# A change to a kernel

A Trainium2 kernel in Tile for eight cores. Each change is traced through the code before it is run; then its result is given, and at the end why.

## The inputs

From the reference program:

~~~python
kernel_name = 'mk_seq_preln_d2_jaxref_r8_d79041'
~~~

The reference program's inputs, by name, type and shape, before any split over the cores:

~~~text
L0_attn_x: bfloat16 [1, 2048, 128]
L0_attn_Wq: bfloat16 [128, 128]
L0_attn_Wk: bfloat16 [128, 128]
L0_attn_Wv: bfloat16 [128, 128]
L0_attn_Wo: bfloat16 [128, 128]
L0_ffn_router_w: bfloat16 [8, 128]
L0_ffn_gate_w: bfloat16 [8, 352, 128]
L0_ffn_up_w: bfloat16 [8, 352, 128]
L0_ffn_down_w: bfloat16 [8, 128, 352]
L1_attn_w_qkv: bfloat16 [128, 3072]
L1_attn_w_conv: bfloat16 [16, 1, 13, 1]
L1_attn_w_fc: bfloat16 [1024, 128]
L1_attn_b_fc: bfloat16 [128]
L1_ffn_gate_w: bfloat16 [8, 128]
L1_ffn_wg: bfloat16 [8, 64, 128]
L1_ffn_wu: bfloat16 [8, 64, 128]
L1_ffn_wd: bfloat16 [8, 128, 64]
L1_ffn_sg: bfloat16 [64, 128]
L1_ffn_su: bfloat16 [64, 128]
L1_ffn_sd: bfloat16 [128, 64]
~~~

## The kernel

This version passes the check below. Parts that the changes do not touch are left out, as marked.

~~~python
import numpy as np
import ml_dtypes
import concourse.bass as bass
from concourse import mybir
BF = mybir.dt.bfloat16
FH = mybir.dt.float16
F32 = mybir.dt.float32
ACT = mybir.ActivationFunctionType
ALU = mybir.AluOpType
AX = mybir.AxisListType
LNEXP = "natural_log_exp_and_others"
GROUPS = [list(range(8))]
CORES = ("core_a", "core_b", "hbm")
NEG = -30000.0
def input_shard_spec():
    return {
        "L0_ffn_gate_w": (CORES, None, None),
        "L0_ffn_up_w": (CORES, None, None),
        "L0_ffn_down_w": (CORES, None, None),
        "L1_attn_w_fc": (CORES, None),
        "L1_ffn_wg": (CORES, None, None),
        "L1_ffn_wu": (CORES, None, None),
        "L1_ffn_wd": (CORES, None, None),
    }
def _slopes():
    return np.power(2.0, -8.0 * np.linspace(0.0, 1.0, 16)).astype(np.float32)
# ... lines 27 to 34 left out
    hi = al.astype(b).astype(np.float32)
    mid = (al - hi).astype(b).astype(np.float32)
    lo = (al - hi - mid).astype(b).astype(np.float32)
# ... lines 38 to 43 left out
    win = np.concatenate([np.where(k >= q, 2.0, 0.0), np.where(k < q, 2.0, 0.0)], axis=1)
# ... lines 45 to 65 left out
def kernel(tc, ins, outs):
    nc = tc.nc
    out = outs[0]
    V, S, G, T = nc.vector, nc.scalar, nc.gpsimd, nc.tensor
# ... lines 70 to 74 left out
    vpad = nc.dram_tensor("vpad_scratch", [2368], FH)
    ET = mybir.EngineType
    with tc.sbuf_pool(name="sb", bufs=1) as sb, tc.psum_pool(name="ps", bufs=1) as pp, tc.manual_schedule(
        engines={ET.PE, ET.Activation, ET.DVE, ET.Pool}
    ):
        def ps(shape, dt=F32, tag="ps", bufs=6, name="pst"):
            return pp.tile(shape, dt, tag=tag, bufs=bufs, name=name)
        def acc(shape, dt=F32, name="acc"):
            return pp.tile(shape, dt, tag="acc", bufs=2, name=name)
        def st(shape, dt, name):
            return sb.tile(shape, dt, name=name)
        def rt(shape, dt, tag, bufs):
            return sb.tile(shape, dt, name=tag, tag=tag, bufs=bufs)
        def mm(o, l, r, start=True, stop=True):
            T.matmul(o, lhsT=l, rhs=r, start=start, stop=stop, skip_group_check=True)
# ... lines 90 to 97 left out
        S.dma_start(out=cb[:], in_=cb_d[:, :])
# ... lines 99 to 113 left out
        win = chh[:, 0:256].rearrange("p (a b) -> p a b", a=2)
# ... lines 115 to 145 left out
        ident = st([128, 128], BF, "ident")
# ... lines 147 to 161 left out
        qp = qk[:, :, 0:16, :]
# ... lines 163 to 165 left out
        vaug = st([128, 3, 16, 17], FH, "vaug")
# ... lines 167 to 222 left out
        ) as cc:
            def allgather(k, dst, src):
                inc = cc.remote_dma_broadcast_einops(dst[:], src[:], remote_sem=cc.sems[k], repeat="R p f -> S p R f")
                cc.wait_inc(cc.sems[k], inc, acquire=[dst[:]])
            def run(tasks):
                for t in tasks:
                    t()
            def warm(n, t=None):
                w_ = ps([128, 512], name="warm") if t is None else t
                w2 = w_[:] if len(w_.shape) == 2 else w_[:].rearrange("p a b -> p (a b)")
                for _ in range(n):
                    mm(w2, ident[:, 0 : w_.shape[0]], zer[:, 0 : w2.shape[1]])
            qkvT = st([128, 3, 128], BF, "qkvT")
            fown = st([128, 2, 128], FH, "fown")
# ... lines 237 to 243 left out
            def b_gu_t(t, n):
                tp = ps([128, 352], BF, name="tp")
                for j in range(4):
                    T.transpose(tp[:, 88 * j : 88 * j + 88], t[:, j, :], ident[0:88, 0:88])
                bt[n] = tp
            def b_gu_c(n, o):
                S.copy(wa_own[:, o : o + 352], bt[n][:])
            def b_down_t():
                tp = ps([128, 3, 128], BF, name="tp")
                for j in range(3):
                    m = 96 if j == 2 else 128
                    T.transpose(tp[0:m, j, :], down_own[:, 128 * j : 128 * j + m], ident[:])
                bt["d"] = tp
            def b_down_c():
                tp = bt["d"]
                S.copy(wa_own[:, 704:960], tp[:, 0:2, :].rearrange("p a b -> p (a b)"))
                S.copy(wa_own[0:96, 960:1088], tp[0:96, 2, :])
                allgather(0, wa, wa_own)
            def b_qkvT():
                tp = ps([128, 4, 128], BF, name="tp")
                for i in range(3):
                    T.transpose(tp[:, i, :], qkvw[:, i, :], ident[:])
                T.transpose(tp[:, 3, :], wl0[:, 3, :], ident[:])
                S.copy(qkvT[:], tp[:, 0:3, :])
                S.copy(woT[:], tp[:, 3, :])
            def b_m():
                for hp in range(2):
                    m_ps = ps([128, 256], name="m_ps")
                    r = slice(64 * hp, 64 * hp + 64)
                    mm(m_ps[:, 0:128], qkvT[r, 0, :], qkvT[r, 1, :], start=True)
                    mm(m_ps[:, 128:256], qkvT[r, 1, :], qkvT[r, 0, :], start=False)
                    S.activation(wb_own[:, 256 * hp : 256 * hp + 256], m_ps[:], ACT.Copy, scale=0.125)
                allgather(1, wb, wb_own)
            def b_f():
                for hp in range(2):
                    f_ps = ps([128, 128], name="f_ps")
                    r = slice(64 * hp, 64 * hp + 64)
                    mm(f_ps[:], qkvT[r, 2, :], wfc[r, :])
                    S.copy(fown[:, hp, :], f_ps[:])
            def b_wc():
                tp = ps([128, 4, 128], BF, name="tp")
                T.transpose(tp[:, 0, :], f1w[:], ident[:])
                T.transpose(tp[:, 1, :], shw[:], ident[:])
                T.transpose(tp[0:64, 2, :], wds[:, 0, :], ident[:])
                T.transpose(tp[64:128, 2, :], wds[:, 0, :], ident[:])
                T.transpose(tp[0:64, 3, :], wds[:, 1, :], ident[:])
                f1T = st([128, 256], BF, "f1T")
                S.copy(f1T[:], tp[:, 0:2, :].rearrange("p a b -> p (a b)"))
                S.copy(wc_own[:, 128:256], tp[:, 2, :])
                S.copy(shT[0:64, 1, :], tp[0:64, 3, :])
                bt["f1T"] = f1T
            def b_wc2():
                f1T = bt["f1T"]
                c_ps = ps([128, 256], name="cen_ps")
                mm(c_ps[:], cen, f1T[:])
                S.copy(wc_own[:, 0:128], c_ps[:, 0:128])
                S.copy(shT[:, 0, :], c_ps[:, 128:256])
                allgather(2, wc, wc_own)
            def b_rw():
                tp = ps([128, 16], BF, name="tp")
                T.transpose(tp[:], rw[:], ident[0:16, 0:16])
                S.copy(rwb[:], tp[:])
            def b_rw2():
                c_ps = ps([128, 16], name="rw_ps")
                mm(c_ps[:], cen, rwb[:])
                S.copy(rwT[:], c_ps[:])
                o_ps = ps([128, 8], name="wr_ps")
                mm(o_ps[:], wof[:], rwT[:, 0:8])
                S.copy(wr0[:], o_ps[:])
                S.copy(xTf[:], xTb[:, 0:2, :].rearrange("p a b -> p (a b)"))
            def b_th():
                th_ps = ps([128, 16, 12], name="th_ps")
                mm(th_ps[:, :, 0:6], rselh[:, 0:128], band[0:16, :, 128:134])
                mm(th_ps[:, :, 6:12], rselh[:, 128:256], band[0:16, :, 122:128])
                for g in range(4):
                    S.copy(th[32 * g : 32 * g + 32, 4 * g : 4 * g + 4, :], th_ps[32 * g : 32 * g + 32, 4 * g : 4 * g + 4, :])
            def ln_stats(a, name):
                mv = st([128, 2], F32, name + "_mv")
                bs = st([128, 6], F32, name + "_bs")
                V.bn_stats(bs[:], a)
                V.bn_aggr(mv[:], bs[:])
                ve = st([128, 1], F32, name + "_ve")
                V.tensor_scalar(ve[:], mv[:, 1:2], 1e-5, None, op0=ALU.add)
                rstd = st([128, 1], F32, name + "_rstd")
                G.tensor_tensor(rstd[:], ve[:], mhalf[:], op=ALU.pow)
                return mv, rstd
            warm(6)
            G.tensor_copy(wof[:], wl0[:, 3, :])
            w_ps = ps([128, 384], BF, name="w_ps")
            for i in range(3):
                T.transpose(w_ps[:, 128 * i : 128 * i + 128], wl0[:, i, :], ident[:])
            wT = st([128, 384], BF, "wT")
            V.tensor_copy(wT[:], w_ps[:])
# ... lines 337 to 341 left out
            for c in range(3):
                T.transpose(x_ps[:, c, :], x3[:, c, :], ident[:])
            xTb = st([128, 3, 128], BF, "xTb")
            V.tensor_copy(xTb[:], x_ps[:])
            wcl = st([128, 384], BF, "wcl")
            V.tensor_tensor(wcl[:], wc_ps[:], wch[:], op=ALU.subtract)
            mv0 = st([128, 3, 2], F32, "mv0")
            for c in range(3):
# ... lines 350 to 353 left out
            V.tensor_scalar(thr[:], mv0[:, :, 1], 1e-5, 1e-12, op0=ALU.add, op1=ALU.mult)
            V.tensor_scalar(qk[:, 2, 16:32, 28], qk[:, 2, 16:32, 24], vt[:, 1:2], None, op0=ALU.mult)
            r_pss = []
            for c in range(3):
                r_ps = ps([128, 48, 8], name="r_ps")
                r_pss.append(r_ps)
            for w_, st_ in ((wch, True), (wcl, False)):
                for c in range(3):
                    mm(r_pss[c][:].rearrange("p a b -> p (a b)"), xTb[:, c, :], w_[:], start=st_, stop=not st_)
            kT = st([128, 4, 3, 128], BF, "kT")
            qT1 = st([128, 2, 4, 128], BF, "qT1")
            qT2 = st([128, 2, 4, 128], BF, "qT2")
            sq, ss, sc, qh = [st([128, 3, 32, 8], F32, "sq"), st([128, 3, 32], F32, "ss"), st([128, 3, 32], F32, "sc"), st([128, 3, 32, 8], F32, "qh")]
            def tr4(src, dst, eng):
                tp = ps([128, 4, 128], BF, name="tp")
                for g in range(4):
                    T.transpose(tp[:, g, :], src[:, 4 * g : 4 * g + 4, :], ident[:])
                (S.copy if eng is S else V.tensor_copy)(dst, tp[:])
            warm(4)
            b_gu_t(gown, "g")
            b_gu_t(uown, "u")
            warm(3)
            for c in range(3):
                S.activation(sq[:, c], r_pss[c][:, 0:32, :], ACT.Square)
            b_gu_c("g", 0)
            b_gu_c("u", 352)
            b_down_t()
            warm(4)
            for c in range(3):
                V.tensor_reduce(ss[:, c], sq[:, c], axis=AX.X, op=ALU.add)
                V.tensor_scalar(ss[:, c], ss[:, c], thr[:, c : c + 1], None, op0=ALU.max)
            for c in range(3):
                S.activation(sc[:, c], ss[:, c], ACT.Ln)
                S.activation(sc[:, c], sc[:, c], ACT.Exp, scale=-0.5)
                V.tensor_tensor(qh[:, c], r_pss[c][:, 0:32, :], sc[:, c].unsqueeze(2).broadcast_to((128, 32, 8)), op=ALU.mult)
            ln0 = st([128, 3], F32, "ln0")
            rstd0 = st([128, 3], F32, "rstd0")
            for c in range(3):
                S.copy(qk[:, c, :, 0:8], qh[:, c])
                G.tensor_copy(kp[:, c, :, 8:16], qk[:, c, 16:32, 0:8])
                if c < 2:
                    G.tensor_copy(qp[:, c, :, 16:24], qk[:, c, 0:16, 0:8])
                V.tensor_tensor(kp[:, c, :, 16:24], qh[:, c, 16:32, :], kp[:, c, :, 0:8], op=ALU.subtract)
                if c < 2:
                    V.tensor_tensor(qp[:, c, :, 8:16], qh[:, c, 0:16, :], qp[:, c, :, 0:8], op=ALU.subtract)
            S.activation(ln0[:], mv0[:, :, 1], ACT.Ln, bias=epsc[:])
            S.activation(rstd0[:], ln0[:], ACT.Exp, scale=-0.5)
            b_down_c()
            tr4(kp[:, 0], kT[:, :, 0, :], S)
            tr4(qp[:, 0], qT1[:, 0], V)
            tr4(kp[:, 1], kT[:, :, 1, :], V)
            for c in range(3):
                S.activation(vaug[:, c, :, 0:8], r_pss[c][:, 32:48, :], ACT.Copy, scale=rstd0[:, c : c + 1])
            nm = st([128, 2, 16], F32, "nm")
            mts = {}
            def max_mm(c, g2, hp):
                tiles = mts[c, g2, hp] = []
                for hh in (2 * hp, 2 * hp + 1):
                    s_ps = ps([128, 2, 160], name="s_ps")
                    edge = bass.AP(tensor=s_ps[:].tensor, offset=s_ps[:].offset, ap=[s_ps[:].ap[0], [160, 2], [128, 2], [1, 32]])
                    mm(edge, ident[:], msk64.unsqueeze(1).broadcast_to((128, 2, 2, 32)), stop=False)
                    tiles.append((hh, s_ps))
                for gi in range(2):
                    g = 2 * g2 + gi
                    for I in range(4):
                        for hh, s_ps in tiles:
                            r = slice(32 * hh, 32 * hh + 32)
                            keys = kT[r, g, c : c + 2, :].rearrange("p a b -> p (a b)")
                            T.matmul(
                                s_ps[32 * I : 32 * I + 32, gi, :], lhsT=qT1[r, c, g, 32 * I : 32 * I + 32], rhs=keys[:, 32 * I : 32 * I + 160],
                                start=False, stop=(gi == 1), skip_group_check=True, tile_position=(32 * hh, 32 * I),
                            )
            def max_red(c, g2, hp):
                for hh, s_ps in mts[c, g2, hp]:
                    h0 = 8 * g2 + hh
                    V.tensor_reduce(nm[:, c, h0 : h0 + 5 : 4], s_ps[:], axis=AX.X, op=ALU.max, negate=True)
            def max_fin(c):
                V.tensor_copy(qp[:, c, :, 24], nm[:, c, :])
                V.tensor_tensor(qp[:, c, :, 29], nm[:, c, :], qp[:, c, :, 24], op=ALU.subtract)
            o_pss = [acc([128, 16, 17], name=f"o_ps{c}") for c in range(2)]
            pend = []
            def st_pair(c, g2, hp, engs=None):
                tiles = []
                late = g2 == 1 or hp == 1
                for hh in (2 * hp, 2 * hp + 1):
                    s_ps = ps([128, 2, 2, 128], name="st_ps")
                    if not late:
                        mm(s_ps[:], ident[:], tri.unsqueeze(1).broadcast_to((128, 2, 2, 128)), stop=False)
                    tiles.append((hh, s_ps))
                for gi in range(2):
                    g = 2 * g2 + gi
                    for seg in range(2):
                        for hh, s_ps in tiles:
                            r = slice(32 * hh, 32 * hh + 32)
                            mm(s_ps[:, gi, seg, :], kT[r, g, c + seg, :], qT2[r, c, g, :], start=(late and gi == 0 and seg == 0), stop=(gi == 1))
                for k, (hh, s_ps) in enumerate(tiles):
                    pT = rt([128, 2, 2, 128], FH, "pT", 6)
                    if late:
                        pe = rt([128, 2, 2, 128], FH, "pe", 3) if g2 == 1 else rt([128, 2, 2, 128], F32, "pe32", 3)
                        S.activation(pe[:], s_ps[:], ACT.Exp)
                    else:
                        S.activation(pT[:], s_ps[:], ACT.Exp)
                    eng = (engs or (G, V))[k] if g2 == 1 else G
                    if not late:
                        pass
                    elif eng is G:
                        G.affine_select(out=pT[:, :, 0, :], in_=pe[:, :, 0, :], pattern=[[0, 2], [-1, 128]], compare_op=ALU.is_ge, fill=0.0, base=0, channel_multiplier=1)
                        G.affine_select(out=pT[:, :, 1, :], in_=pe[:, :, 1, :], pattern=[[0, 2], [1, 128]], compare_op=ALU.is_ge, fill=0.0, base=-1, channel_multiplier=-1)
                    else:
                        V.tensor_tensor(pT[:], pe[:], win.unsqueeze(1).broadcast_to((128, 2, 2, 128)), op=ALU.min)
                    pend.append((c, g2, hh, pT))
            seen = set()
            def pv(n):
                for _ in range(n):
                    c, g2, hh, pT = pend.pop(0)
                    for gi in range(2):
                        h = 4 * (2 * g2 + gi) + hh
                        for seg in range(2):
                            mm(o_pss[c][:, h, :], pT[:, gi, seg, :], vaug[:, c + seg, h, :], start=c not in seen, stop=True)
                            seen.add(c)
            max_mm(0, 0, 0)
            max_red(0, 0, 0)
            max_mm(0, 0, 1)
            for c in range(3):
                V.scalar_tensor_tensor(vaug[:, c, :, 8:16], in0=r_pss[c][:, 32:48, :], scalar=rstd0[:, c : c + 1], in1=vaug[:, c, :, 0:8], op0=ALU.mult, op1=ALU.subtract)
            max_red(0, 0, 1)
            b_qkvT()
            max_mm(0, 1, 0)
            tr4(kp[:, 2], kT[:, :, 2, :], S)
            max_red(0, 1, 0)
            max_mm(0, 1, 1)
            tr4(qp[:, 1], qT1[:, 1], S)
            b_m()
            max_red(0, 1, 1)
            max_fin(0)
            max_mm(1, 0, 0)
            max_red(1, 0, 0)
            tr4(qp[:, 0], qT2[:, 0], V)
            b_wc()
            max_mm(1, 0, 1)
            max_red(1, 0, 1)
            st_pair(0, 0, 0)
            b_rw()
            max_mm(1, 1, 0)
            max_red(1, 1, 0)
            st_pair(0, 0, 1)
            max_mm(1, 1, 1)
            max_red(1, 1, 1)
            max_fin(1)
            st_pair(0, 1, 0)
            pv(2)
            tr4(qp[:, 1], qT2[:, 1], V)
            b_wc2()
            st_pair(0, 1, 1)
            st_pair(1, 0, 0)
            pv(4)
            b_rw2()
            st_pair(1, 0, 1)
            pv(2)
            b_f()
            x1 = st([128, 2, 128], F32, "x1")
            xn2 = st([128, 2, 128], BF, "xn2")
            xb = st([128, 2, 128], BF, "xb")
            msk = st([128, 2, 8], BF, "msk")
            def post(c):
                o_ps = o_pss[c]
                cs = slice(128 * c, 128 * c + 128)
                rden = st([128, 16], F32, f"rden{c}")
                V.reciprocal(rden[:], o_ps[:, :, 16])
                oh = st([128, 16, 8], F32, f"oh{c}")
                S.copy(oh[:], o_ps[:, :, 0:8])
                of = st([128, 16, 8], F32, f"of{c}")
                V.tensor_tensor(of[:], oh[:], o_ps[:, :, 8:16], op=ALU.add)
                V.tensor_tensor(of[:], of[:], rden[:].unsqueeze(2).broadcast_to((128, 16, 8)), op=ALU.mult)
                yield
                oT_ps = ps([128, 128], name="oT_ps")
                warm(12, oT_ps)
                T.transpose(oT_ps[:], of[:].rearrange("p a b -> p (a b)"), identf[:])
                oT = st([128, 128], F32, f"oT{c}")
                V.tensor_copy(oT[:], oT_ps[:])
                yield
                l_ps = ps([128, 8], name="l_ps")
                mm(l_ps[:], xTf[:, cs], rwT[:, 0:8], stop=False)
                a_ps = ps([128, 128], name="a_ps")
                warm(4, a_ps)
                mm(a_ps[:], oT[:], woT[:])
                mm(l_ps[:], oT[:], wr0[:], start=False)
                V.tensor_tensor(x1[:, c, :], a_ps[:], x3[:, c, :], op=ALU.add)
                mv, rstd = ln_stats(x1[:, c, :], f"ln2{c}")
                lmax = st([128, 1], F32, f"lmax{c}")
                V.tensor_reduce(lmax[:], l_ps[:], axis=AX.X, op=ALU.max)
                V.tensor_scalar(msk[:, c, :], l_ps[:], lmax[:], None, op0=ALU.is_equal)
                yield
                mT_ps = ps([8, 128], BF, name="mT_ps")
                T.transpose(mT_ps[:], msk[:, c, :], ident[:])
                V.tensor_copy(mT[0:8, cs], mT_ps[:])
                V.tensor_scalar(xn2[:, c, :], x1[:, c, :], mv[:, 0:1], rstd[:], op0=ALU.subtract, op1=ALU.mult)
                yield
                t_ps = ps([128, 128], BF, name="t_ps")
                T.transpose(t_ps[:], xn2[:, c, :], ident[:])
                V.tensor_copy(xb[:, c, :], t_ps[:])
                yield
            p0 = post(0)
            next(p0)
            st_pair(1, 1, 0)
            next(p0)
            pv(2)
            next(p0)
            st_pair(1, 1, 1, (V, V))
            S.preload_act_table(ACT.Silu)
            pv(2)
            next(p0)
            pv(2)
            warm(2)
            next(p0)
            pv(2)
            xm = st([128, 2, 8, 128], BF, "xm")
            xmm = st([128, 2, 8, 128], BF, "xmm")
            y_pss = []
            quads = []
            for e4 in range(2):
                quads.append(([(e, j) for e in (4 * e4, 4 * e4 + 1) for j in range(2)], 128))
                quads.append(([(e, j) for e in (4 * e4 + 2, 4 * e4 + 3) for j in range(2)], 128))
                quads.append(([(e, 2) for e in range(4 * e4, 4 * e4 + 4)], 96))
            work = [(c, u, m) for c in range(2) for u, m in quads]
            gs, hbs = {}, {}
            def gmm(i):
                c, units, m = work[i]
                g_ps = ps([128, 4, 128], name="g_ps")
                for k, (e, j) in enumerate(units):
                    mm(g_ps[0:m, k, :], wa[:, e, 128 * j : 128 * j + m], xb[:, c, :], start=(k == 0))
                sg = rt([128, 4, 128], BF, "sg", 4)
                S.activation(sg[0:m], g_ps[0:m], ACT.Silu)
                gs[i] = sg
            def umm(i):
                c, units, m = work[i]
                u_ps = ps([128, 4, 128], name="u_ps")
                for k, (e, j) in enumerate(units):
                    mm(u_ps[0:m, k, :], wa[:, e, 352 + 128 * j : 352 + 128 * j + m], xm[:, c, e, :], start=(k == 0))
                hb = rt([128, 4, 128], BF, "hb", 5)
                V.tensor_tensor(hb[0:m], u_ps[0:m], gs[i][0:m], op=ALU.mult)
                hbs[i] = hb
            def down(i):
                c, units, m = work[i]
                if i % 6 == 0:
                    y_pss.append(acc([128, 128], name="y_ps"))
                for k, (e, j) in enumerate(units):
                    mm(
                        y_pss[c][:], hbs[i][0:m, k, :], wa[0:m, e, 704 + 128 * j : 832 + 128 * j],
                        start=(i % 6 == 0 and k == 0), stop=(i % 6 == 5 and k == 3),
                    )
            def xmask(c, e4):
                b_ps = ps([128, 4, 128], name="b_ps")
                for k in range(4):
                    mm(b_ps[:, k, :], sel0[:, 4 * e4 + k, :], mT[:, 128 * c : 128 * c + 128], start=(k == 0))
                S.copy(xmm[:, c, 4 * e4 : 4 * e4 + 4, :], b_ps[:])
            def xmul(c, e4):
                v_ = slice(4 * e4, 4 * e4 + 4)
                V.tensor_tensor(xm[:, c, v_, :], xmm[:, c, v_, :], xb[:, c, :].unsqueeze(1).broadcast_to((128, 4, 128)), op=ALU.mult)
            p1 = post(1)
            next(p1)
            next(p1)
            next(p1)
            xmask(0, 0)
            xmask(0, 1)
            warm(2)
            gmm(0)
            next(p1)
            xmul(0, 0)
            gmm(1)
            next(p1)
            xmul(0, 1)
            umm(0)
            gmm(2)
            umm(1)
            xmask(1, 0)
            down(0)
            gmm(3)
            umm(2)
            xmask(1, 1)
# ... lines 634 to 645 left out
            def post2a(c):
                V.tensor_tensor(x2[:, c, :], y_pss[c][:], x1[:, c, :], op=ALU.add)
                sts.append(ln_stats(x2[:, c, :], f"l1{c}"))
            def post2b(c):
                mv, rstd = sts[c]
                V.tensor_scalar(xna[:, c, 0:128], x2[:, c, :], mv[:, 0:1], rstd[:], op0=ALU.subtract, op1=ALU.mult)
            for i in range(4, 12):
                gmm(i)
# ... lines 654 to 667 left out
            e_ps = ps([128, 16], name="e_ps")
            wt = acc([128, 512], name="wt")
            warm(6, wt)
            mm(e_ps[:], xna[:, 0, 0:128], selm[:, 0:16], start=True, stop=False)
            mm(e_ps[:], xna[:, 1, 0:128], selm[:, 16:32], start=False, stop=True)
            V.tensor_copy(xe_own[:], e_ps[:])
            allgather(3, xT, xe_own)
            G.tensor_tensor(x2b[:], x2[:], bfc[:].unsqueeze(1).broadcast_to((128, 2, 128)), op=ALU.add)
            xt_ps = ps([128, 2, 128], FH, name="xt_ps")
            xr_ps = ps([128, 2, 128], name="xr_ps")
# ... lines 678 to 681 left out
            S.copy(xrT[:], xr_ps[:])
            warm(4, wt)
            xl = xT[:, :, 12:16]
            ko_ps = ps([128, 2, 32], name="ko_ps")
            for hp in range(2):
                mm(ko_ps[:, hp, :], wb_own[:, 256 * hp + 128 : 256 * hp + 256], xl)
            xlc = st([128, 32], FH, "xlc")
            V.tensor_copy(xlc[:].rearrange("p (a b) -> p a b", a=8), xl)
# ... lines 690 to 699 left out
            KT = st([128, 16, 32], FH, "KT")
# ... lines 701 to 705 left out
            QT = st([128, 512], FH, "QT")
            S.copy(QT[:], q_ps[:].rearrange("p a b -> p (a b)"))
            KTf = KT[:].rearrange("p a b -> p (a b)")
            s2o = ps([64, 32], name="s2o")
            for hp in range(2):
                mm(s2o[32 * hp : 32 * hp + 32, :], xlc[:], ko[:, hp, :])
            s2 = ps([128, 4, 32], name="s2")
            for hh in range(4):
# ... lines 714 to 717 left out
            def s1_mm(c):
                s1 = ps([128, 16, 32], name="s1")
                mm(s1[:].rearrange("p a b -> p (a b)"), xrT[:, c, :], KTf)
                s1s[c] = s1
            def s1_max(c):
                m1 = st([128, 16], F32, f"m1_{c}")
                V.tensor_reduce(m1[:], s1s[c][:], axis=AX.X, op=ALU.max)
                d1s[c] = m1
            def s1_sub(c):
                t1 = st([128, 16, 32], F32, f"t1_{c}")
                V.tensor_tensor(t1[:], s1s[c][:], d1s[c][:].unsqueeze(2).broadcast_to((128, 16, 32)), op=ALU.subtract)
                t1s[c] = t1
            def s1_nmax(c):
                m1 = st([128, 16], F32, f"m1_{c}")
                V.tensor_reduce(m1[:], s1s[c][:], axis=AX.X, op=ALU.max, negate=True)
                d1s[c] = (m1, st([128, 16, 32], F32, f"t1_{c}"), st([128, 16], F32, f"d1c_{c}"))
            def s1_expa(c, lo, hi):
                m1, t1, d1_ = d1s[c]
                for h in range(lo, hi):
                    S.activation(t1[:, h, :], s1s[c][:, h, :], ACT.Exp, bias=m1[:, h : h + 1], accum_out=d1_[:, h : h + 1])
            def s1_nrm(c):
                m1, t1, d1_ = d1s[c]
                V.reciprocal(d1_[:], d1_[:])
                G.tensor_tensor(a1[:, c], t1[:], d1_[:].unsqueeze(2).broadcast_to((128, 16, 32)), op=ALU.mult)
            def s1_exp(c):
                S.activation(t1s[c][:], t1s[c][:], ACT.Exp)
            def s1_sum(c):
                d1_ = st([128, 16], F32, f"d1c_{c}")
                V.tensor_reduce(d1_[:], t1s[c][:], axis=AX.X, op=ALU.add)
                V.reciprocal(d1_[:], d1_[:])
                G.tensor_tensor(a1[:, c], t1s[c][:], d1_[:].unsqueeze(2).broadcast_to((128, 16, 32)), op=ALU.mult)
            th1 = st([128, 4, 32], F32, "th1")
            a1h = st([128, 4, 32], FH, "a1h")
            def sh_mm():
                s1 = ps([128, 4, 32], name="s1h")
                for g in range(4):
                    mm(s1[32 * g : 32 * g + 32].rearrange("p a b -> p (a b)"), xh[:].rearrange("p a b -> p (a b)"), KTf[:, 128 * g : 128 * g + 128])
                s1s[2] = s1
            def sh_max():
                m1 = st([128, 4], F32, "m1_2")
                V.tensor_reduce(m1[:], s1s[2][:], axis=AX.X, op=ALU.max)
                d1s[2] = m1
            def sh_exp():
                V.tensor_tensor(th1[:], s1s[2][:], d1s[2][:].unsqueeze(2).broadcast_to((128, 4, 32)), op=ALU.subtract)
                S.activation(th1[:], th1[:], ACT.Exp)
            def sh_sum():
                d1_ = st([128, 4], F32, "d1c_2")
                V.tensor_reduce(d1_[:], th1[:], axis=AX.X, op=ALU.add)
                d1s[2] = d1_
            def sh_nrm():
                V.reciprocal(d1s[2][:], d1s[2][:])
                G.tensor_tensor(a1h[:], th1[:], d1s[2][:].unsqueeze(2).broadcast_to((128, 4, 32)), op=ALU.mult)
            nm3 = st([128, 4], F32, "nm3")
            p3 = st([128, 4, 256], FH, "p3")
            p3T = st([128, 2, 512], FH, "p3T")
            s3s = []
            def s3_mm():
                for g2 in range(2):
                    s3 = ps([128, 2, 256], name="s3")
                    for k in range(2):
                        g = 2 * g2 + k
                        mm(s3[:, k, :], QT[:, 128 * g : 128 * g + 128], xnT[:])
                    s3s.append(s3)
            def s3_max(g2):
                V.tensor_reduce(nm3[:, 2 * g2 : 2 * g2 + 2], s3s[g2][:], axis=AX.X, op=ALU.max, negate=True)
                for k in range(2):
                    g = 2 * g2 + k
                    S.activation(p3[:, g, :], s3s[g2][:, k, :], ACT.Exp, bias=nm3[:, g : g + 1])
            def s3_tr(g2):
                tp = ps([128, 2, 256], FH, name="tp")
                for c in range(2):
                    for k in range(2):
                        T.transpose(tp[:, c, 128 * k : 128 * k + 128], p3[:, 2 * g2 + k, 128 * c : 128 * c + 128], identh[:])
                S.copy(p3T[:, :, 256 * g2 : 256 * g2 + 256], tp[:])
            def s3_u(g2):
                u3 = ps([128, 2, 130], name="u3")
                for s_ in range(2):
                    for c in range(2):
                        mm(u3[:, s_, :], p3T[:, c, 256 * g2 + 128 * s_ : 256 * g2 + 128 * s_ + 128], xna[:, c, 0:130], start=(s_ == 0 and c == 0), stop=(c == 1))
                for k in range(2):
                    S.copy(a2a_oh[:, 4 * g2 + k : 4 * g2 + k + 3 : 2, 0:130], u3[64 * k : 64 * k + 64])
            def s3_mx():
                mm_ps = ps([64, 4, 2], name="mm_ps")
                mm(mm_ps[:, :, 0], identf[:, 0:64], nm3[:])
                mm(mm_ps[:, :, 1], identf[:, 64:128], nm3[:])
                S.copy(a2a_own[:, :, 65], mm_ps[:].rearrange("p a b -> p (a b)"))
            def s3_send():
                inc = cc.remote_dma_broadcast_einops(a2a[:], a2a_own[:], remote_sem=cc.sems[4], rearrange="R p S f -> S p R f")
                cc.wait_inc(cc.sems[4], inc, acquire=[a2a[:]])
# ... lines 807 to 845 left out
            def pinv():
                X = st([64, 128], F32, "X0")
                V.tensor_scalar(X[:, 64:128], abd[:], cinv[:, 0:1], None, op0=ALU.mult)
                V.tensor_scalar(X[:, 0:64], y0_ps[:], cinv[:, 0:1], -4.0, op0=ALU.mult, op1=ALU.mult)
                for it in range(6):
# ... lines 851 to 856 left out
                    B = st([64, 128], F32, f"B_{it}")
                    V.scalar_tensor_tensor(B[:, lo:], in0=X[:, lo:], scalar=28.0, in1=q_ps[:, lo:], op0=ALU.mult, op1=ALU.add)
                    t_ps = ps([64, 128], name="t_ps")
                    mm(t_ps[:, lo:], W2[:], B[:, lo:])
                    D = st([64, 128], F32, f"D_{it}")
                    V.scalar_tensor_tensor(D[:, lo:], in0=X[:, lo:], scalar=52.0 / 15, in1=q_ps[:, lo:], op0=ALU.mult, op1=ALU.add)
                    yield
                    Xn = st([64, 128], F32, f"X_{it + 1}")
                    V.scalar_tensor_tensor(Xn[:, lo:], in0=D[:, lo:], scalar=15.0 / 16, in1=t_ps[:, lo:], op0=ALU.mult, op1=ALU.add)
                    X = Xn
                    yield
                fin["Zt"] = X[:, 64:128]
            c_pss = []
            def conv_main(g2):
                c_ps = ps([128, 2, 256], name="c_ps")
                c_pss.append(c_ps)
                for gi in range(2):
                    for hh in range(4):
                        h = 4 * (2 * g2 + gi) + hh
                        o_ = c_ps[32 * hh : 32 * hh + 32, gi, :]
                        mm(o_[:, 0:134], a1[:, 0, h, :], band[:, h, 6:140], start=(gi == 0), stop=False)
                        mm(o_[:, 122:256], a1[:, 1, h, :], band[:, h, 0:134], start=False, stop=False)
            def conv_halo(g2):
                for gi in range(2):
                    for hh in range(4):
                        h = 4 * (2 * g2 + gi) + hh
                        o_ = c_pss[g2][32 * hh : 32 * hh + 32, gi, :]
                        mm(o_[:, 0:6], a1h[:, hh, :], th[:, h, 0:6], start=False, stop=False)
                        mm(o_[:, 250:256], a1h[:, hh, :], th[:, h, 6:12], start=False, stop=(gi == 1))
                (V.tensor_copy if g2 else S.copy)(acT[:, 2 * g2 : 2 * g2 + 2, :], c_pss[g2][:])
            un = st([64, 128], F32, "un")
            wr = st([64, 8], F32, "wr")
            dw = st([64, 8, 64], FH, "dw")
            ucs = []
            def comb_w():
                mx = st([64, 1], F32, "mx")
                V.tensor_reduce(mx[:], a2a[:, :, 65], axis=AX.X, op=ALU.min)
                S.activation(wr[:], a2a[:, :, 65], ACT.Exp, bias=mx[:], scale=-1.0)
                G.tensor_tensor(dw[:], identf[0:64, 0:64].unsqueeze(1).broadcast_to((64, 8, 64)), wr[:].unsqueeze(2).broadcast_to((64, 8, 64)), op=ALU.mult)
            def comb(lo, hi):
                if lo == 0:
                    ucs.append(ps([64, 129], name="uc"))
                for r_ in range(lo, hi):
                    mm(ucs[0][:], dw[:, r_, :], a2a_h[:, r_, 0:129], start=(r_ == 0), stop=(r_ == 7))
            def comb_u():
                rl = st([64, 1], F32, "rl")
                V.reciprocal(rl[:], ucs[0][:, 128:129])
                V.tensor_scalar(un[:], ucs[0][:, 0:128], rl[:, 0:1], None, op0=ALU.mult)
            L = lambda f, *a: (lambda: f(*a))
            W = lambda n: L(warm, n, wt)
            xxT = acc([128, 256], name="xxT")
            yas = []
            def xxi(c):
                mm(xxT[:, 128 * c : 128 * c + 128], x2b[:, c, :], identf[:], start=(c == 0), stop=False)
            def yai(c, k):
                if k == 0:
                    yas.append(ps([128, 128], name="ya_ps"))
                mm(yas[c][:], perm[:, k, c, :], x2b[:, k, :], start=(k == 0), stop=False)
            bg = [
# ... lines 916 to 922 left out
            for k_, _ in enumerate(pinv()):
                run(bg[k_])
            warm(1, wt)
            Zt = fin["Zt"]
            zu_ps = ps([128, 64], name="zu_ps")
# ... lines 928 to 931 left out
            for k in range(4):
                hp = k % 2
                mm(g_ps[32 * k : 32 * k + 32, :], zu[:, 32 * hp : 32 * hp + 32], fown[:, hp, :])
            V.tensor_scalar(g_own[:], g_ps[:], vt[:, 2:3], None, op0=ALU.mult)
            allgather(5, gall, g_own)
            S.preload_act_table(ACT.Silu)
            yai(1, 0)
            yai(1, 1)
# ... lines 940 to 942 left out
            conv_halo(1)
            warm(3, wt)
            xx3 = st([128, 2, 128], F32, "xx3")
            xf3 = st([128, 2, 128], F32, "xf3")
# ... lines 947 to 949 left out
            def ya(c):
                for r_ in range(8):
                    mm(yas[c][:], aT[:, r_ // 2, c, :], gall[:, r_, :], start=False, stop=(r_ == 7))
# ... lines 953 to 956 left out
            xs_ = xxT[:].rearrange("p (t c) -> p c t", c=2)
            sts.append(ln_stats(yas[0][:], "ln40"))
            V.tensor_copy(xb3[:], xs_)
            S.copy(xf3[:], xs_)
            sts.append(ln_stats(yas[1][:], "ln41"))
            gps, ups = [], []
            sh_ps = ps([128, 2, 128], name="sh_ps")
            for c in range(2):
                g_ = ps([128, 8, 64], name="g_")
                mm(g_[:], xb3[:, c, :], wc[:, :, 0:64])
                gps.append(g_)
                if c == 0:
                    l3_ps = ps([128, 2, 8], name="l3_ps")
                    for k in range(2):
                        mm(l3_ps[:, k, :], xf3[:, k, :], rwT[:, 8:16])
            sg = st([128, 2, 9, 64], BF, "sg1")
            S.activation(sg[:, 0, 0:8, :], gps[0][:], ACT.Silu, scale=sts[0][1][:])
            for c in range(2):
                mm(sh_ps[:, c, :], xb3[:, c, :], shT[:, 0, :], start=(c == 0))
                u_ = ps([128, 8, 64], name="u_")
                mm(u_[:], xb3[:, c, :], wc[:, :, 64:128])
                ups.append(u_)
            lm3 = st([128, 2], F32, "lm3")
            V.tensor_reduce(lm3[:], l3_ps[:], axis=AX.X, op=ALU.max)
            dl = st([128, 2, 8], F32, "dl")
            V.tensor_tensor(dl[:], l3_ps[:], lm3[:].unsqueeze(2).broadcast_to((128, 2, 8)), op=ALU.subtract)
            hr = st([128, 2], F32, "hr")
            th3 = st([128, 2, 8], F32, "th3")
# ... lines 985 to 987 left out
            for c in range(2):
                S.activation(th3[:, c, :], dl[:, c, :], ACT.Tanh, scale=hr[:, c : c + 1])
                V.max(top[:, c, :], dl[:, c, :])
            uw = st([128, 2, 9, 64], FH, "uw")
            h1 = st([128, 2, 9, 64], BF, "h1")
            S.activation(sg[:, 1, 0:8, :], gps[1][:], ACT.Silu, scale=sts[1][1][:])
            ub = st([128, 8, 64], FH, "ub")
            S.copy(ub[:], ups[1][:])
            for c in range(2):
                S.activation(sg[:, c, 8, :], sh_ps[:, c, 0:64], ACT.Silu, scale=sts[c][1][:])
                S.activation(uw[:, c, 8, :], sh_ps[:, c, 64:128], ACT.Copy, scale=sts[c][1][:])
            for c in range(2):
                S.copy(xx3[:, c, :], yas[c][:])
# ... lines 1001 to 1004 left out
            den = st([128, 2, 8], F32, "den")
            V.tensor_scalar(den[:], th3[:], -1.0, 1.0, op0=ALU.mult, op1=ALU.add)
            V.reciprocal(den[:], den[:])
            e3 = st([128, 2, 8], F32, "e3")
            es = st([128, 2], F32, "es")
            cw = st([128, 2, 8], F32, "cw")
            for c in range(2):
                V.scalar_tensor_tensor(e3[:, c, :], in0=th3[:, c, :], scalar=1.0, in1=den[:, c, :], op0=ALU.add, op1=ALU.mult, accum_out=es[:, c : c + 1])
            V.reciprocal(es[:], es[:])
            for c in range(2):
                V.scalar_tensor_tensor(cw[:, c, :], in0=dl[:, c, :], scalar=top[:, c, 1:2], in1=e3[:, c, :], op0=ALU.is_ge, op1=ALU.mult)
                V.tensor_tensor(es[:, c : c + 1], es[:, c : c + 1], sts[c][1][:], op=ALU.mult)
            for c in range(2):
                cwb = cw[:, c, :].unsqueeze(2).broadcast_to((128, 8, 64))
                V.scalar_tensor_tensor(h1[:, c, 0:8, :], in0=uw[:, c, 0:8, :], scalar=es[:, c : c + 1], in1=cwb, op0=ALU.mult, op1=ALU.mult)
            hsT = st([64, 2, 128], BF, "hsT")
            hs_ps = ps([64, 2, 128], BF, name="hs_ps")
            warm(5, wt)
            for c in range(2):
                hT = st([128, 4, 128], BF, f"hT{c}")
                hf = h1[:, c].rearrange("p a b -> p (a b)")
                h_ps = ps([128, 4, 128], BF, name="h_ps")
                for j in range(4):
                    T.transpose(h_ps[:, j, :], hf[:, 128 * j : 128 * j + 128], ident[:])
                (V.tensor_copy if c else S.copy)(hT[:], h_ps[:])
                if c == 0:
                    for k in range(2):
                        T.transpose(hs_ps[:, k, :], h1[:, k, 8, :], ident[:])
                    S.copy(hsT[:], hs_ps[:])
                    warm(1, wt)
                f_ps = ps([128, 128], name="f_ps3")
                for j in range(4):
                    mm(f_ps[:], hT[:, j, :], wdm[:, j, :], start=(j == 0), stop=False)
                mm(f_ps[:], hsT[:, c, :], shT[0:64, 1, :], start=False, stop=True)
                V.tensor_tensor(y_own[:, c, :], f_ps[:], xx3[:, c, :], op=ALU.add)
                inc = cc.remote_dma_broadcast_einops(yall[:, :, c, :], y_own[:, c, :], remote_sem=cc.sems[6 + c], repeat="R p f -> S p R f")
            for c in range(2):
                cc.wait_inc(cc.sems[6 + c], inc, acquire=[yall[:, :, c, :]])
            nc.sync.dma_start(out=out[0].rearrange("(r p c) d -> p r (c d)", r=8, c=2), in_=yall[:].rearrange("p r c d -> p r (c d)"))
~~~

## The check

Each version is built for the chip and then run in the instruction-level simulator with its race detector on. The run must end, and the outputs must be finite and agree with the reference within bounds. A version can fail by a data race, a semaphore race, a deadlock, NaN or inf, wrong values, a read of memory that it has not written, or a refusal by the build. The simulator fills memory that was never written with NaN and refuses most reads of bytes that still belong to an earlier tile. Tile gives a tile its slot at its first write; tiles of one tag take their slots in the order in which the code first writes them, while other ready work may be reordered; a deadlock over slots is found when the kernel is built. The race detector takes semaphore waits and drains, with what follows from them, as order. Queue order serves between TensorE's matmuls and transposes, except in the row-tile case below; on another engine it does not order a compute instruction's write after an earlier compute instruction's read, whatever the distance. It also counts as data races, when nothing orders them, two engines on one PSUM bank and 32-partition quadrant, reads included; two matmuls from different row tiles of one tiling mode into one bank and quadrant; and two Pool instructions in which different Q7 cores both read or both write the same 16 partitions, the cores being counted from each operand's start partition. A wait on an engine's compute instruction covers its earlier compute instructions. Most reads of SBUF or PSUM bytes last written under another tensor's name are refused, padding included.

## Change 1, to the kernel above

~~~diff
--- before.py
+++ after.py
@@ -369,41 +369,54 @@
                 for g in range(4):
                     T.transpose(tp[:, g, :], src[:, 4 * g : 4 * g + 4, :], ident[:])
                 (S.copy if eng is S else V.tensor_copy)(dst, tp[:])
-            warm(4)
             b_gu_t(gown, "g")
             b_gu_t(uown, "u")
-            warm(3)
+            warm(4)
             for c in range(3):
                 S.activation(sq[:, c], r_pss[c][:, 0:32, :], ACT.Square)
             b_gu_c("g", 0)
             b_gu_c("u", 352)
             b_down_t()
             warm(4)
-            for c in range(3):
+            def q_ss(c):
                 V.tensor_reduce(ss[:, c], sq[:, c], axis=AX.X, op=ALU.add)
                 V.tensor_scalar(ss[:, c], ss[:, c], thr[:, c : c + 1], None, op0=ALU.max)
-            for c in range(3):
-                S.activation(sc[:, c], ss[:, c], ACT.Ln)
-                S.activation(sc[:, c], sc[:, c], ACT.Exp, scale=-0.5)
+            def q_sc(lo, hi):
+                S.activation(sc[:, lo:hi], ss[:, lo:hi], ACT.Ln)
+                S.activation(sc[:, lo:hi], sc[:, lo:hi], ACT.Exp, scale=-0.5)
+            def q_qh(c):
                 V.tensor_tensor(qh[:, c], r_pss[c][:, 0:32, :], sc[:, c].unsqueeze(2).broadcast_to((128, 32, 8)), op=ALU.mult)
-            ln0 = st([128, 3], F32, "ln0")
-            rstd0 = st([128, 3], F32, "rstd0")
-            for c in range(3):
                 S.copy(qk[:, c, :, 0:8], qh[:, c])
+            def q_lo(c):
                 G.tensor_copy(kp[:, c, :, 8:16], qk[:, c, 16:32, 0:8])
                 if c < 2:
                     G.tensor_copy(qp[:, c, :, 16:24], qk[:, c, 0:16, 0:8])
                 V.tensor_tensor(kp[:, c, :, 16:24], qh[:, c, 16:32, :], kp[:, c, :, 0:8], op=ALU.subtract)
                 if c < 2:
                     V.tensor_tensor(qp[:, c, :, 8:16], qh[:, c, 0:16, :], qp[:, c, :, 0:8], op=ALU.subtract)
+            ln0 = st([128, 3], F32, "ln0")
+            rstd0 = st([128, 3], F32, "rstd0")
+            q_ss(0)
+            q_ss(1)
+            q_sc(0, 2)
+            q_qh(0)
+            q_qh(1)
+            q_ss(2)
             S.activation(ln0[:], mv0[:, :, 1], ACT.Ln, bias=epsc[:])
             S.activation(rstd0[:], ln0[:], ACT.Exp, scale=-0.5)
-            b_down_c()
+            q_lo(0)
+            q_lo(1)
+            q_sc(2, 3)
             tr4(kp[:, 0], kT[:, :, 0, :], S)
             tr4(qp[:, 0], qT1[:, 0], V)
             tr4(kp[:, 1], kT[:, :, 1, :], V)
+            q_qh(2)
             for c in range(3):
                 S.activation(vaug[:, c, :, 0:8], r_pss[c][:, 32:48, :], ACT.Copy, scale=rstd0[:, c : c + 1])
+            q_lo(2)
+            for c in range(3):
+                V.scalar_tensor_tensor(vaug[:, c, :, 8:16], in0=r_pss[c][:, 32:48, :], scalar=rstd0[:, c : c + 1], in1=vaug[:, c, :, 0:8], op0=ALU.mult, op1=ALU.subtract)
+            b_down_c()
             nm = st([128, 2, 16], F32, "nm")
             mts = {}
             def max_mm(c, g2, hp):
@@ -427,11 +440,23 @@
                 for hh, s_ps in mts[c, g2, hp]:
                     h0 = 8 * g2 + hh
                     V.tensor_reduce(nm[:, c, h0 : h0 + 5 : 4], s_ps[:], axis=AX.X, op=ALU.max, negate=True)
-            def max_fin(c):
-                V.tensor_copy(qp[:, c, :, 24], nm[:, c, :])
-                V.tensor_tensor(qp[:, c, :, 29], nm[:, c, :], qp[:, c, :, 24], op=ALU.subtract)
+            def max_fin(c, g2):
+                v_ = slice(8 * g2, 8 * g2 + 8)
+                V.tensor_copy(qp[:, c, v_, 24], nm[:, c, v_])
+                V.tensor_tensor(qp[:, c, v_, 29], nm[:, c, v_], qp[:, c, v_, 24], op=ALU.subtract)
+            def tr2(c, g2, eng):
+                tp = ps([128, 2, 128], BF, name="tp")
+                for k in range(2):
+                    g = 2 * g2 + k
+                    T.transpose(tp[:, k, :], qp[:, c, 4 * g : 4 * g + 4, :], ident[:])
+                (S.copy if eng is S else V.tensor_copy)(qT2[:, c, 2 * g2 : 2 * g2 + 2, :], tp[:])
             o_pss = [acc([128, 16, 17], name=f"o_ps{c}") for c in range(2)]
             pend = []
+            vms = []
+            def vmask(n):
+                for _ in range(n):
+                    pT, pe = vms.pop(0)
+                    V.tensor_tensor(pT[:], pe[:], win.unsqueeze(1).broadcast_to((128, 2, 2, 128)), op=ALU.min)
             def st_pair(c, g2, hp, engs=None):
                 tiles = []
                 late = g2 == 1 or hp == 1
@@ -447,9 +472,9 @@
                             r = slice(32 * hh, 32 * hh + 32)
                             mm(s_ps[:, gi, seg, :], kT[r, g, c + seg, :], qT2[r, c, g, :], start=(late and gi == 0 and seg == 0), stop=(gi == 1))
                 for k, (hh, s_ps) in enumerate(tiles):
-                    pT = rt([128, 2, 2, 128], FH, "pT", 6)
+                    pT = rt([128, 2, 2, 128], FH, "pT", 12)
                     if late:
-                        pe = rt([128, 2, 2, 128], FH, "pe", 3) if g2 == 1 else rt([128, 2, 2, 128], F32, "pe32", 3)
+                        pe = rt([128, 2, 2, 128], FH, "pe", 5) if g2 == 1 else rt([128, 2, 2, 128], F32, "pe32", 4)
                         S.activation(pe[:], s_ps[:], ACT.Exp)
                     else:
                         S.activation(pT[:], s_ps[:], ACT.Exp)
@@ -460,7 +485,7 @@
                         G.affine_select(out=pT[:, :, 0, :], in_=pe[:, :, 0, :], pattern=[[0, 2], [-1, 128]], compare_op=ALU.is_ge, fill=0.0, base=0, channel_multiplier=1)
                         G.affine_select(out=pT[:, :, 1, :], in_=pe[:, :, 1, :], pattern=[[0, 2], [1, 128]], compare_op=ALU.is_ge, fill=0.0, base=-1, channel_multiplier=-1)
                     else:
-                        V.tensor_tensor(pT[:], pe[:], win.unsqueeze(1).broadcast_to((128, 2, 2, 128)), op=ALU.min)
+                        vms.append((pT, pe))
                     pend.append((c, g2, hh, pT))
             seen = set()
             def pv(n):
@@ -471,46 +496,40 @@
                         for seg in range(2):
                             mm(o_pss[c][:, h, :], pT[:, gi, seg, :], vaug[:, c + seg, h, :], start=c not in seen, stop=True)
                             seen.add(c)
-            max_mm(0, 0, 0)
-            max_red(0, 0, 0)
-            max_mm(0, 0, 1)
-            for c in range(3):
-                V.scalar_tensor_tensor(vaug[:, c, :, 8:16], in0=r_pss[c][:, 32:48, :], scalar=rstd0[:, c : c + 1], in1=vaug[:, c, :, 0:8], op0=ALU.mult, op1=ALU.subtract)
-            max_red(0, 0, 1)
-            b_qkvT()
-            max_mm(0, 1, 0)
+            def mx(c, g2, hp):
+                max_mm(c, g2, hp)
+                max_red(c, g2, hp)
+            mx(0, 0, 0)
             tr4(kp[:, 2], kT[:, :, 2, :], S)
-            max_red(0, 1, 0)
-            max_mm(0, 1, 1)
+            mx(0, 0, 1)
+            max_fin(0, 0)
             tr4(qp[:, 1], qT1[:, 1], S)
-            b_m()
-            max_red(0, 1, 1)
-            max_fin(0)
-            max_mm(1, 0, 0)
-            max_red(1, 0, 0)
-            tr4(qp[:, 0], qT2[:, 0], V)
-            b_wc()
-            max_mm(1, 0, 1)
-            max_red(1, 0, 1)
+            mx(0, 1, 0)
+            tr2(0, 0, S)
+            mx(0, 1, 1)
+            max_fin(0, 1)
             st_pair(0, 0, 0)
+            tr2(0, 1, V)
+            mx(1, 0, 0)
+            st_pair(0, 0, 1)
+            mx(1, 0, 1)
+            max_fin(1, 0)
+            st_pair(0, 1, 0)
             b_rw()
-            max_mm(1, 1, 0)
-            max_red(1, 1, 0)
-            st_pair(0, 0, 1)
-            max_mm(1, 1, 1)
-            max_red(1, 1, 1)
-            max_fin(1)
-            st_pair(0, 1, 0)
+            tr2(1, 0, V)
+            mx(1, 1, 0)
+            st_pair(0, 1, 1)
+            vmask(1)
+            mx(1, 1, 1)
+            max_fin(1, 1)
             pv(2)
-            tr4(qp[:, 1], qT2[:, 1], V)
-            b_wc2()
-            st_pair(0, 1, 1)
             st_pair(1, 0, 0)
+            vmask(1)
+            tr2(1, 1, V)
+            b_rw2()
+            pv(2)
+            st_pair(1, 0, 1)
             pv(4)
-            b_rw2()
-            st_pair(1, 0, 1)
-            pv(2)
-            b_f()
             x1 = st([128, 2, 128], F32, "x1")
             xn2 = st([128, 2, 128], BF, "xn2")
             xb = st([128, 2, 128], BF, "xb")
@@ -557,16 +576,20 @@
             next(p0)
             st_pair(1, 1, 0)
             next(p0)
+            b_qkvT()
+            vmask(1)
+            next(p0)
+            st_pair(1, 1, 1)
+            b_m()
+            pv(4)
+            next(p0)
+            vmask(1)
             pv(2)
             next(p0)
-            st_pair(1, 1, 1, (V, V))
-            S.preload_act_table(ACT.Silu)
+            b_wc()
             pv(2)
-            next(p0)
-            pv(2)
-            warm(2)
-            next(p0)
-            pv(2)
+            b_f()
+            b_wc2()
             xm = st([128, 2, 8, 128], BF, "xm")
             xmm = st([128, 2, 8, 128], BF, "xmm")
             y_pss = []
@@ -612,6 +635,7 @@
                 V.tensor_tensor(xm[:, c, v_, :], xmm[:, c, v_, :], xb[:, c, :].unsqueeze(1).broadcast_to((128, 4, 128)), op=ALU.mult)
             p1 = post(1)
             next(p1)
+            S.preload_act_table(ACT.Silu)
             next(p1)
             next(p1)
             xmask(0, 0)
@@ -1020,6 +1044,7 @@
             hsT = st([64, 2, 128], BF, "hsT")
             hs_ps = ps([64, 2, 128], BF, name="hs_ps")
             warm(5, wt)
+            hTs = []
             for c in range(2):
                 hT = st([128, 4, 128], BF, f"hT{c}")
                 hf = h1[:, c].rearrange("p a b -> p (a b)")
@@ -1027,11 +1052,13 @@
                 for j in range(4):
                     T.transpose(h_ps[:, j, :], hf[:, 128 * j : 128 * j + 128], ident[:])
                 (V.tensor_copy if c else S.copy)(hT[:], h_ps[:])
+                hTs.append(hT)
                 if c == 0:
                     for k in range(2):
                         T.transpose(hs_ps[:, k, :], h1[:, k, 8, :], ident[:])
                     S.copy(hsT[:], hs_ps[:])
-                    warm(1, wt)
+            for c in range(2):
+                hT = hTs[c]
                 f_ps = ps([128, 128], name="f_ps3")
                 for j in range(4):
                     mm(f_ps[:], hT[:, j, :], wdm[:, j, :], start=(j == 0), stop=False)
~~~

### Trace

1. The hunks, in order.
 - Hunk 1: two warm-ups become one `warm(4)` after the g/u transposes. The q/k scaling is split into `q_ss`, `q_sc`, `q_qh`, `q_lo`. The vaug 8:16 write moves up and `b_down_c` moves below it. Touches tag "ps", `r_pss`, `ss`, `sc`, `qh`, `qk`.
 - Hunk 2: `max_fin` takes g2; `tr2` fills half of `qT2[:, c]`; `vms`/`vmask` are new.
 - Hunk 3: tag pT 6→12, pe 3→5, pe32 3→4.
 - Hunk 4: the V mask is deferred into `vms`.
 - Hunk 5: new order of max, transpose, score, `pv` and weight-prep calls; the vaug 8:16 loop is gone from here.
 - Hunk 6: `post(0)` is interleaved with `b_qkvT`, `b_m`, `b_wc`, `b_f`, `b_wc2`; P8 drops `(V, V)`.
 - Hunk 7: `preload_act_table(ACT.Silu)` moves behind the first `next(p1)`.
 - Hunks 8 and 9: the tail is split into a transpose loop and a matmul loop; `warm(1, wt)` goes.

2. "ps" slots in hunk 1; there are six. The three `r_ps` tiles are live, then g, u and the warm tile make six. Next comes d. Does d find a slot? The warm tile has no reader, and `b_gu_c("g", 0)` and `b_gu_c("u", 352)` stand before `b_down_t()`. After the next warm-up the live set is r0, r1, r2, d, which leaves two slots. Strict rotation would make the starting kernel's seventh tile wait for r0, whose last reader comes far later; that kernel builds, so free slots are taken in any order. `tr4(kp[:, 0])`, `tr4(qp[:, 0])` and `tr4(kp[:, 1])` each fill one tile and copy it out in the same call, so two slots carry them. r0–r2 end at the `scalar_tensor_tensor` loop and d ends at `b_down_c()`, both before the first `mx`. No cycle.

3. Data in hunk 1. `q_ss(0)`, `q_ss(1)` read `sq`, whose three Squares were issued earlier. `q_sc(0, 2)` covers `ss[:, 0:2]`, shape [128,2,32], both halves written. `q_qh(0)` and `q_qh(1)` use `sc[:, 0]` and `sc[:, 1]`. `q_ss(2)` precedes `q_sc(2, 3)`, and that precedes `q_qh(2)`. `q_lo(c)` reads `qk[:, c, :, 0:8]`, written by the S copy in `q_qh(c)`, for c = 0, 1 and 2. The vaug 0:8 copies need `rstd0`, written above them, and the 8:16 loop follows them. The Trainium skill's PSUM page makes ScalarE and VectorE reads of one bank a collision; here both read the same `r_ps` tile, so Tile serialises them as a same-bank pair within one tensor.

4. Cycles across in-order queues in hunk 1. S runs `q_sc(0,2)`, two copies, ln0, rstd0, `q_sc(2,3)`, then the kp0 copy. `q_sc(2,3)` waits for V's `q_ss(2)`, which waits for V's `q_qh(1)`, which waits for S's first `q_sc`. Every arrow points to earlier code. Closed.

5. `max_fin` by halves. For g2 = 0, hh = 0..3 writes nm columns hh and hh+4, so 0–7; for g2 = 1, h0 = 11 gives 11 and 15, so 8–15. `max_fin(0, 0)` follows `mx(0,0,0)` and `mx(0,0,1)`; `max_fin(0, 1)` follows both `mx(0,1,*)`; the c = 1 halves follow likewise. Does the new value leak into qT1? `qT1[:, 0]` is transposed before any `max_fin`, and `tr4(qp[:, 1], qT1[:, 1], S)` comes before `max_fin(1, 0)`, with `max_fin(0, 0)` touching c = 0 only. The values are right.

6. `tr2` coverage. For g2 = 0 it transposes heads 0–3 and 4–7 into tp [128,2,128] and copies to `qT2[:, c, 0:2, :]`, the same shape. Calls and first uses: `tr2(0,0)` before `st_pair(0,0,0)`; `tr2(0,1)` before `st_pair(0,1,0)`; `tr2(1,0)` before `st_pair(1,0,0)`; `tr2(1,1)` before `st_pair(1,1,0)`. Each follows its `max_fin`. For keys, `mx(0,0,0)` reads kT segments 0 and 1, ready; `mx(1,0,0)` reads 1 and 2, and segment 2 is filled after `mx(0,0,0)`. Nothing unwritten is read.

7. Deferred masks. Could `pv` read a pT that no one has filled? Number the pairs P1 (0,0,0), P2 (0,0,1), P3 (0,1,0), P4 (0,1,1), P5 (1,0,0), P6 (1,0,1), P7 (1,1,0), P8 (1,1,1). Default engines put k = 1 of P3, P4, P7 and P8 in `vms`; P2 and P6 go to G. `vmask(1)` after P4 takes P3; after P5 it takes P4; after P7 and `b_qkvT` it takes P7; after P8 and `b_m` it takes P8. `pv` pops: 2 = P1, 2 = P2, 4 = P3 and P4, then 4 = P5 and P6, 2 = P7, 2 = P8: sixteen in all. P4's mask precedes the `pv(4)`, P7's and P8's precede their pops. The c = 0 entries finish before `post(0)` reads `o_pss[0]`, and c = 1 before `post(1)`.

8. Slots of pT and pe. A deferred pT gets its slot at `vmask`. At most eight pT are outstanding (P1–P4, P2–P5, P3–P6, P5–P8) against 12. pe holds at most P3 and P4, four, against 5; pe32 holds two per pair against 4. Growth is 6 × 1024 + 2 × 1024 + 2048 = 10 KiB per partition; the total cannot be formed with the allocations left out. The pieces visible give no sign of the limit.

9. Weight preparation moved late. woT is written in `b_qkvT()`, and its first reader, `mm(a_ps[:], oT[:], woT[:])`, is in the third step of `post(0)`. Steps one and two run before `b_qkvT()`, step three after `vmask(1)`. Five `next(p0)` calls meet five yields. `rwT`, `wr0` and `xTf` come from `b_rw2`, before `p0`, with `b_rw` ahead of it. `b_m` and `b_f` follow `b_qkvT`; `b_wc2` follows `b_wc` and finds `bt["f1T"]`. Sends keep the order 0, 1, 2 on separate semaphores, and both halves of `wc_own` are written before the send. Their consumers, `ko`, `fown`, `wc`, `shT`, come much later.

10. "ps" tiles in hunks 5 and 6: `mx` and `st_pair` hold two each and read them within the call; `tr2`, `b_*` and each `post` step are self-contained. No reader is postponed past a following allocation. Does the stacking of row tiles change? `max_mm` and `st_pair` still give each hh its own bank, and `b_m` each hp its own; a slot handed on has been read by S or V first.

11. Silu preload. All Exp work, P8 included, precedes it; the first `post(1)` step on S is a copy, and `ln_stats` uses Pool's pow. `gmm(0)` follows.

12. Tail. h_ps0, hs_ps and h_ps1 are filled and copied out in the first loop, then two f_ps. `hTs[c]` are separate named tiles; `hsT` is written in trip 0 before both readers. The loop's `inc` still reaches the waits. The local `mx` in `comb_w` shadows the new function only inside itself. Closed.

13. Weighing: no fault was found. The riskiest new access is the matmul in `pv` on a pT whose mask is deferred; the `vmask(1)` before each matching `pv` closes it. Next is woT, closed by `b_qkvT()` ahead of the third `next(p0)`. The residue is the unseen space total and unseen lines. The forecast is a pass.

Verdict before the run: it passes the check (chance of passing: 85 in 100).

### Result

The version passed the check.

## Why change 1 passed

A near version deadlocked:

~~~text
concourse.bass_interp.DeadlockException: Deadlock detected!
Tile pT_696 (needed by I-697, InstActivation from kernel.py::480) is waiting for a slot of tag 'pT' (without tag= or offset=, a tile's tag is its name) of pool 'sb' (bufs=6); all of that tag's slots are held by pT_550, pT_555, pT_594, pT_599, pT_641, pT_694.
If the tiles on a line above must be live at the same time, raise bufs= for their tag or give some of them another tag.
Core 0, ins I-698, InstTensorTensor from kernel.py::459 deadlocked waiting for instruction I-697, InstActivation from kernel.py::480 to start in instruction I-698
[cut]
~~~

From that version to this one:

~~~diff
--- before.py
+++ after.py
@@ -473,7 +473,7 @@
                             mm(s_ps[:, gi, seg, :], kT[r, g, c + seg, :], qT2[r, c, g, :], start=(late and gi == 0 and seg == 0), stop=(gi == 1))
                 for k, (hh, s_ps) in enumerate(tiles):
-                    pT = rt([128, 2, 2, 128], FH, "pT", 6)
+                    pT = rt([128, 2, 2, 128], FH, "pT", 12)
                     if late:
-                        pe = rt([128, 2, 2, 128], FH, "pe", 3) if g2 == 1 else rt([128, 2, 2, 128], F32, "pe32", 3)
+                        pe = rt([128, 2, 2, 128], FH, "pe", 5) if g2 == 1 else rt([128, 2, 2, 128], F32, "pe32", 4)
                         S.activation(pe[:], s_ps[:], ACT.Exp)
                     else:
~~~

The easiest place to break was the slot count of tag `pT`. The starting kernel masked on V inside `st_pair`. Now `vms.append((pT, pe))` defers that first write to a later `vmask(1)`, and the releasing `pv` calls come later, with `b_rw2()` now ahead of one of them. The starting kernel also has eight `pT` due before its `pv(4)`, with six slots, but there nothing stands between the scores of (1,0,0) and that `pv(4)`.

In order of first writes, after the first `pv(2)` frees pair (0,0,0), the slots hold both tiles of (0,0,1), both of (0,1,0) and one of (0,1,1): five. `st_pair(1, 0, 0)` adds two, and the mask of (0,1,1) an eighth, before the next `pv(2)`. `rt([128, 2, 2, 128], FH, "pT", 12)` covers eight.

With six the near version stopped there. Its message has pT_694 as the sixth holder and pT_696, written by Exp I-697, without a slot. I-698, the V mask, waits for I-697, because tiles of one tag are first written in code order. The blocked write is thus an Exp of `st_pair(1, 0, 0)`, not a deferred mask.

The slot needed is freed by the `pv(2)` after `b_rw2()`. Likely, since the message is cut, `mm(o_ps[:], wof[:], rwT[:, 0:8])` on TensorE waits for `S.copy(rwT[:], c_ps[:])`, which stands behind I-697 on ScalarE, so that `pv(2)` is never reached.

The rule comes from the message and the stated slot rule. The larger pe and pe32 counts are not named by it; that 8 slots would do was not run.

On a chip. No chip run of this version is shown, and a pass in the simulator leaves that open.

The trace in hindsight. Step 8 decided it: its maximum of eight `pT` against 12 is right, and the near version shows six is too few. Its list is partly false: "P1–P4" and "P5–P8" hold seven slots each, since the last mask of each group follows a `pv`; only P2–P5 and P3–P6 reach eight.

Step 11 is false in "All Exp work, P8 included, precedes it": `s1_expa`, `s3_max` and `comb_w` issue Exp later; of the printed Exps, those of the first layer's attention and its input norm (`rstd0`) precede.

Step 13 ranked the unfilled `pT` read first, not the slots. Step 2's free-slot order was inferred, and step 8's space doubt rested on left-out allocations; the pass settles that the build found room.

To carry over. When the first writes of a tag's tiles, or the reads that release them, are moved, count the slots held up to each releasing read, and check whether the engine that releases waits on work queued behind the blocked write.
